# A change to a kernel

A Trainium2 kernel in raw Bass. Each change is traced through the code before it is run; then its result is given, and at the end why.

## The inputs

From the reference program:

~~~python
kernel_name = 'mk_macaron_d1_jaxref_r8_b66e17'
~~~

The reference program's inputs, by name, type and shape:

~~~text
L0_attn_x: float32 [4, 512, 128]
L0_attn_ln1_g: float32 [128]
L0_attn_ln1_b: float32 [128]
L0_attn_wq: float32 [128, 128]
L0_attn_wk: float32 [128, 128]
L0_attn_wv: float32 [128, 128]
L0_attn_wo: float32 [128, 128]
L0_attn_ln2_g: float32 [128]
L0_attn_ln2_b: float32 [128]
L0_attn_w1: float32 [128, 512]
L0_attn_w2: float32 [512, 128]
L0_ffn_router_W: float32 [128, 8]
L0_ffn_router_b: float32 [8]
L0_ffn_W1: float32 [8, 128, 512]
L0_ffn_b1: float32 [8, 512]
L0_ffn_W2: float32 [8, 512, 128]
L0_ffn_b2: float32 [8, 128]
~~~

## The kernel

This version passes the check below. Parts that the changes do not touch are left out, as marked.

~~~python
import numpy as np
import concourse.bass as bass
from concourse import mybir
from contextlib import ExitStack
P = 128
D = 128
B = 4
S = 512
TOK = B * S
T = TOK // P
GT = S // P
NG = T // GT
NE = 8
F = 512
FC = F // P
# ... lines 16 to 31 left out
MEAN_AT, RSTD_AT, TOK_AT, LG_AT = D, D + 1, D + 2, D + 4
PW = LG_AT + NE
# ... lines 34 to 50 left out
W1_AT, B1_AT, B2_AT, W2_AT, EW = 0, F, F + FC, F + FC + D, F + FC + D + FC * D
# ... lines 52 to 54 left out
def macaron_kernel(nc, x_d, g1_d, b1_d, wq_d, wk_d, wv_d, wo_d, g2_d, b2_d, w1_d, w2_d,
# ... lines 56 to 69 left out
    with ctx:
        def sb(name, shape, dt=f32):
            return ctx.enter_context(nc.sbuf_tensor(name, shape, dt))
        def sem(name):
            return ctx.enter_context(nc.semaphore(name))
        x = sb("x", [P, T, D])
        xi = sb("xi", [P, T, D])
        xn = sb("xn", [P, T, D])
        stat = sb("stat", [P, GT, 6])
# ... lines 79 to 91 left out
        w2 = sb("w2", [P, FC, D])
# ... lines 93 to 97 left out
        eb1r = sb("eb1r", [NE * FC, P])
# ... lines 99 to 101 left out
        before = sb("before", [P, P], bf16)
# ... lines 103 to 150 left out
        pay = sb("pay", [P, T, PW])
# ... lines 152 to 159 left out
        h1 = sb("h1", [P, 2, GT, D])
        h1T = sb("h1T", [D, 2, S])
        eqrq = sb("eqrq", [D, 2, 2, S])
        eq, rq = eqrq[:, 0, :, :], eqrq[:, 1, :, :]
        Xp = eqrq[:, :, :, :].rearrange("p a b s -> p (a b s)")[:, 0:UNROLL * PW].rearrange("p (u w) -> p u w", w=PW)
        phiq = sb("phiq", [D, 2, S])
        ek = sb("ek", [P, 2, GT, D])
        rk = sb("rk", [P, 2, GT, D])
        phik = sb("phik", [P, 2, GT, D])
        vx = sb("vx", [P, 2, GT, D + 1])
        KVm = sb("KVm", [P, 2, D + H])
        den = sb("den", [P, 2, GT, H])
        rden = sb("rden", [P, 2, GT, H])
        att = sb("att", [P, 2, GT, D])
        attT = sb("attT", [D, 2, S])
        level = ewc_own[:, 0:FC, 0:S // 2].bitcast(i16)
        actT = sb("actT", [P, 2, FC, S])
        ewc = [ewc_own[:, u, :] for u in range(UNROLL)]
        bank = [ctx.enter_context(nc.psum_tensor(f"bank{i}", [P, 512], f32)) for i in range(8)]
        x_in = [sem(f"x_in{g}") for g in range(NG)]
        rw_in = sem("rw_in")
        rb_in = sem("rb_in")
# ... lines 182 to 187 stand in the diff
        dve_chain = sem("dve_chain")
        ebias_ready = sem("ebias_ready")
        rwmean_ps = sem("rwmean_ps")
        rwc_ready = sem("rwc_ready")
        eb1_T = sem("eb1_T")
        stats_ready = sem("stats_ready")
        rstd_ready = sem("rstd_ready")
        shift_ready = sem("shift_ready")
        xn_ready = sem("xn_ready")
        xn_by_pool = sem("xn_by_pool")
        xn_stored = [sem(f"xn_stored{g}") for g in range(NG)]
        xnT_ps = sem("xnT_ps")
        xnT_ready = sem("xnT_ready")
        logits_ps = sem("logits_ps")
        lg_ready = sem("lg_ready")
        ex_ready = sem("ex_ready")
        oh_ready = sem("oh_ready")
        rank_ps = sem("rank_ps")
        eid_ready = sem("eid_ready")
        inq_ready = sem("inq_ready")
        sums_ready = sem("sums_ready")
        hits_ps = sem("hits_ps")
# ... lines 210 to 268 left out
        level_ready = sem("level_ready")
        act_ready = sem("act_ready")
        w2_ps = sem("w2_ps")
        x3_ready = sem("x3_ready")
        res_ready = sem("res_ready")
# ... lines 274 to 292 left out
        LN = [(kind, b) for kind in ("m0", "l", "m1") for b in range(B)]
        LN_AT = {k: i + 1 for i, k in enumerate(LN)}
        def uses(ahead):
            return len(range(ahead, NT, UNROLL))
        class Tile:
            def __init__(self, k):
                self.k, self.parity, self.slot = k, k % 2, k % RING
                self.ahead, self.round = k % UNROLL, k // UNROLL
        def load_list(eng, table, most):
            return nc.values_load_multi_w_load_instructions(
                table, [eng.engine], min_val=0, max_val=most,
                skip_runtime_bounds_check_because="the engine that makes the table clamps all of it to this range")[1]
        def within(value, most):
            return nc.s_assert_within(value, min_val=0, max_val=most, skip_runtime_bounds_check_because=
                                      "codes are clamped to 0 to 128, and 128 is taken as 127")
        def expert_of(code):
            return within(within(code - (code >> (TPE_BITS + 3)), NE * TPE - 1) >> TPE_BITS, NE - 1)
        def load_rows(eng, t, code):
            eng.dma_start(Xp[:, t.ahead, :], row_scr_v[bass.ds(code, 1), :, :].squeeze(0)).then_inc(xp_in[t.ahead], 16)
        def group_of(k):
            return [k < n for n in UPTO].index(True)
        def tiles_of(g):
            return UPTO[g] - (UPTO[g - 1] if g else 0)
        def load_w2(eng, experts):
# ... lines 317 to 322 stand in the diff
            first = k + 2 if m == 0 and k > DEEP else k + 1
            return range(first, min(NT, k + (3 if m == 0 and k >= DEEP else 2)))
        def xn_bank(m, g):
            return 0 if m else g % 2
# ... lines 327 to 333 stand in the diff
        @block.sync
        def _(sp):
            for g in range(NG):
                sp.dma_start(x[:, g * GT:(g + 1) * GT, :], x_v[:, g, :, :]).then_inc(x_in[g], 16)
            sp.dma_start(rb[:, :], rb_d.unsqueeze(0).broadcast_to([P, NE])).then_inc(rb_in, 16)
            sp.dma_start(eb1r[:, :], eb1_d.rearrange("e (c p) -> (e c) p", p=P)).then_inc(eb_in, 16)
            sp.dma_start(ew[:, :, B2_AT:W2_AT], eb2_d.unsqueeze(0).broadcast_to([P, NE, D])).then_inc(ew_in, 16)
            sp.dma_start(ew[:, :, W1_AT:W1_AT + F], ew1_d.rearrange("e p f -> p e f")).then_inc(ew_in, 16)
            load_w2(sp, range(NE - W2_BY_ACT))
            attention_weights = [(gb[:, j:j + 1], v.rearrange("(d a) -> d a", a=1))
                                 for j, v in enumerate((g1_d, b1_d, g2_d, b2_d))]
            attention_weights += [(wkv[:, 0:D], wk_d), (wkv[:, D:2 * D], wv_d), (wq[:, :], wq_d), (wo[:, :], wo_d),
                                  (w1[:, :], w1_d), (w2[:, :, :], w2_d.rearrange("(c p) d -> p c d", p=P))]
            def load_weights(t, e):
                sp.dma_start(ewc[t.ahead], ew[:, bass.ds(e, 1), 0:CW].squeeze(1)).then_inc(ewc_in[t.ahead], 16)
            def store_slots(k):
                sp.dma_start(slot_scr_v[:, k, :], ysb[:, k, :]).then_inc(y_stored[group_of(k)], 16)
            sp.wait_ge(whole_ready, 1)
            codes = load_list(sp, codei[0:1, 0:NT], NE * TPE - 1)
            sp.wait_ge(ew_in, 16 * 2)
            sp.wait_ge(ebias_ready, 1)
            for k in range(NT):
                t = Tile(k)
                if k == 1:
                    sp.wait_ge(g_in[0], 16)
                if k >= FIRST:
                    sp.wait_ge(xg_T, max(1, k - LEAD))
                if k >= UNROLL:
                    sp.wait_ge(y_ready, 1 + k - UNROLL)
                    store_slots(k - UNROLL)
                load_weights(t, expert_of(codes[k]))
            for n, k in enumerate(range(NT - UNROLL, NT)):
# ... lines 366 to 372 stand in the diff
                n = min(T * D, FILL - at)
                sp.dma_start(row_fill_v[:, at:at + n], xn[:, :, :].rearrange("p t d -> p (t d)")[:, 0:n]).then_inc(fill_done, 16)
            sp.wait_ge(list_ready, 1)
            first = load_list(sp, lists[0:1, 1, 0:FIRST], NE - 1)
            sp.wait_ge(b2_halved, 1)
            for k in range(FIRST):
                load_weights(Tile(k), first[k])
            sp.wait_ge(codes_ready, 1)
            codes = load_list(sp, lists[0:1, 0, 0:NT], CODES - 1)
            for k in range(FIRST, NT):
                t = Tile(k)
                if k == FIRST + 1:
                    for g in range(NG):
                        sp.wait_ge(scattered[g], 16 * GT)
                    for n in range(SURE, UNROLL):
                        load_rows(sp, Tile(n), codes[n])
                if k >= UNROLL:
                    sp.wait_ge(out_done[t.ahead], 16 * t.round)
                    load_rows(sp, t, codes[k])
                    sp.wait_ge(o_ready, 1 + k - UNROLL)
                sp.wait_ge(xg_T, NT + max(1, k - LEAD))
                load_weights(t, expert_of(codes[k]))
            for u in range(UNROLL):
                sp.wait_ge(out_done[u], 16 * uses(u))
        @block.gpsimd
        def _(pool):
# ... lines 399 to 446 left out
            def first_rstd(n):
                ts = slice(n * GT, (n + 1) * GT)
                pool.wait_ge(stats_ready, n + 1)
                link(g.tensor_scalar(vin[:, n % 2, :, 0:1], mv[:, ts, 1:2], 1.0, EPS, ALU.mult, ALU.add))
                g.tensor_tensor(out=rstd[:, ts, 0:1], in0=vin[:, n % 2, :, 0:1], in1=mhalf[:, :, 0:1], op=ALU.pow
                                ).then_inc(rstd_ready, 1)
            def normaliser(at):
                kind, n = LN[at]
                pool.wait_ge(stats_ready, at + 1)
                a, ts = at % 2, slice(n * GT, (n + 1) * GT)
                v = pay[:, ts, RSTD_AT:RSTD_AT + 1] if kind == "m1" else mv[:, ts, 1:2]
                g.tensor_scalar(vin[:, a, :, 0:1], v, 1.0, EPS, ALU.mult, ALU.add).then_inc(pool_chain, 1)
                chain[0] += 1
                if kind == "m1":
# ... lines 461 to 504 left out
            g.memset(pay[:, :, TOK_AT + 1:LG_AT], 0.0).then_inc(pay_ready, 1)
            g.iota(pay[:, :, TOK_AT:TOK_AT + 1].bitcast(i32).squeeze(2).rearrange("p (b j) -> p b j", j=GT),
# ... lines 507 to 540 left out
            def first_rows(b):
                pool.wait_ge(a_ready, b + 1)
                pool.wait_ge(h1T_ps, b - 1)
                for t in range(b * GT, b * GT + H1_BY_POOL):
                    last = g.tensor_scalar(h1[:, b % 2, t % GT, :], x[:, t, :], rstd[:, t, 1:2], shift[:, t, 1:2],
                                           ALU.mult, ALU.add)
                last.then_inc(h1_by_pool, 1)
            def second_rows(b):
                pool.wait_ge(rstd_ready, LN_AT["l", b])
# ... lines 550 to 553 left out
                for t in range(b * GT, (b + 1) * GT):
                    last = g.tensor_scalar(h1[:, b % 2, t % GT, :], xi[:, t, :], rstd[:, t, 0:1], shift[:, t, 0:1],
                                           ALU.mult, ALU.add)
                last.then_inc(h2_by_pool, 1)
            def residuals(b):
                if b % 2 == 0:
                    pool.wait_ge(h2_by_pool, 1 + b // 2)
                else:
                    pool.wait_ge(h2_ready, 1 + b // 2)
                g.tensor_tensor(out=xi[:, b * GT:(b + 1) * GT, :], in0=xi[:, b * GT:(b + 1) * GT, :],
                                in1=x[:, b * GT:(b + 1) * GT, :], op=ALU.add).then_inc(res_ready, 1)
            def scatter_rows(b, part=range(GT)):
                pool.wait_ge(pos_ready, b + 1)
                for j in part:
                    t = b * GT + j
                    g.indirect_dma_start(out=row_scr, out_offset=bass.IndirectOffsetOnAxis(ap=posu1[:, t:t + 1], axis=0),
                                         in_=pay[:, t, :], in_offset=None).then_inc(scattered[b], 16)
            def store_rows():
                for k in range(NT):
                    t = Tile(k)
                    pool.wait_ge(o_ready, k + 1)
                    g.indirect_dma_start(
                        out=out_rows, in_=ysb[:, k, :], in_offset=None, bounds_check=TOK - 1, oob_is_err=False,
                        out_offset=bass.IndirectOffsetOnAxis(ap=Xp[:, t.ahead, TOK_AT:TOK_AT + 1].bitcast(u32), axis=0)
                        ).then_inc(out_done[t.ahead], 16)
            move_rows()
# ... lines 580 to 586 stand in the diff
            first_rows(3)
            normaliser(LN_AT["l", 0] - 1)
            second_rows(0)
            normaliser(LN_AT["l", 1] - 1)
            residuals(0)
            normaliser(LN_AT["l", 2] - 1)
            second_rows(2)
            residuals(1)
            normaliser(LN_AT["l", 3] - 1)
            residuals(2)
            normaliser(LN_AT["m1", 0] - 1)
            residuals(B - 1)
            pool.wait_ge(fill_done, 16 * len(range(0, FILL, T * D)))
            for b in range(1, B):
                ahead_of = GT // 2 if b + 1 < B else 1
                scatter_rows(b - 1, range(ahead_of))
                normaliser(LN_AT["m1", b] - 1)
                scatter_rows(b - 1, range(ahead_of, GT))
            scatter_rows(B - 1)
            store_rows()
        @block.scalar
        def _(act):
# ... lines 609 to 624 left out
            def experts(m):
                for k in range(NT):
# ... lines 627 to 629 left out
                    for c in range(FC):
                        if k + 1 == NT and c % 2 == 0:
                            act.wait_ge(last_ps, m * FC // 2 + 1 + c // 2)
# ... lines 633 to 665 left out
            def row_hits():
                act.wait_ge(const_ready, 12)
                act.wait_ge(rf_ready, 1)
                for n, t in enumerate(range(T - ROWS_BY_ACT, T)):
                    last = A(off_row[:, n, :], rowid[:, :], ACT.Abs, scale=-1.0, bias=rf[:, t:t + 1])
                last.then_inc(off_ready, 1)
                act.wait_ge(off_ready, 1)
                for n, t in enumerate(range(T - ROWS_BY_ACT, T)):
                    A(inr[:, t, :], off_row[:, n, :], ACT.Relu, scale=minus_token1[:, t:t + 1], bias=token1[:, t:t + 1]
                      ).then_inc(inr_by_act, 1)
            act.dma_start(rw[:, :], rw_d).then_inc(rw_in, 16)
            nc.scalar.preload_act_table_set("natural_log_exp_and_others")
            for g in range(NG):
                take_xn(0, g)
            renormalise(0)
            renormalise(1)
            store_xn(0)
            store_xn(1)
            renormalise(3)
            store_xn(3)
            store_xn(POOL_ROWS)
            exponentials()
# ... lines 688 to 694 stand in the diff
                A(h1T[:, b % 2, :], bank[0][:, :], ACT.Identity, scale=gb[:, 0:1], bias=gb[:, 1:2]
                  ).then_inc(h1T_ready, 1)
            def attention_input(b):
                act.wait_ge(a_ready, b + 1)
                for t in range(b * GT, (b + 1) * GT):
                    last = A(xi[:, t, :], x[:, t, :], ACT.Identity, scale=rstd[:, t, 0:1], bias=shift[:, t, 0:1])
                last.then_inc(xi_ready, 1)
            def take_kv(b):
                s = b % 2
                act.wait_ge(k_ps, b + 1)
                A(ek[:, s, :, :], bank[3][:, :].rearrange("p (t d) -> p t d", d=D), ACT.Exp)
                A(rk[:, s, :, :], bank[3][:, :].rearrange("p (t d) -> p t d", d=D), ACT.Relu).then_inc(k_out, 1)
                act.wait_ge(v_ps, b + 1)
                A(vx[:, s, :, 0:D], bank[4][:, :].rearrange("p (t d) -> p t d", d=D), ACT.Copy).then_inc(v_out, 1)
            def take_q(b, attention=None):
                s = b % 2
                act.wait_ge(q_ps, b + 1)
                A(eq[:, s, :], bank[2][:, :], ACT.Exp)
                if attention is not None:
                    take_att(attention)
                A(rq[:, s, :], bank[2][:, :], ACT.Relu).then_inc(q_out, 1)
            def normal2(b):
                act.wait_ge(rstd_ready, LN_AT["l", b])
                for t in range(b * GT, (b + 1) * GT):
                    last = A(h1[:, b % 2, t % GT, :], xi[:, t, :], ACT.Identity, scale=rstd[:, t, 0:1], bias=shift[:, t, 0:1])
# ... lines 720 to 726 left out
            def lookup(b, chunks=range(FC)):
                for c in chunks:
                    act.wait_ge(level_ready, b * FC + c + 1)
# ... lines 730 to 762 left out
            lookup(1, range(2, FC))
# ... lines 764 to 766 left out
            lookup(2, range(2, FC))
            lookup(3, range(2))
            take_xn(1, 1)
            lookup(3, range(2, FC))
            take_xn(1, 2)
            take_last_xn()
            nc.scalar.preload_act_table(ACT.Exp)
            act.wait_ge(codes_ready, 1)
            codes = load_list(act, lists[0:1, 0, 0:SURE], CODES - 1)
            for g in range(NG - 1):
                act.wait_ge(scattered[g], 16 * GT)
            for k in range(SURE):
                load_rows(act, Tile(k), codes[k])
            experts(1)
        @block.tensor
        def _(pe):
            mm = nc.tensor.matmul
            def keep_warm(n):
                for _ in range(n):
                    mm(bank[2][:, :], ones_bf[:, :], bc(ones_bf[:, :].unsqueeze(1), [P, 4, P]), start=True, stop=True)
            pe.wait_ge(const_ready, 2)
            keep_warm(5)
            def turn_xn(m, g):
# ... lines 790 to 806 stand in the diff
                                             pay[:, T - GT + j, 0:D], ident[:, :])
                if j % 2 == 1:
                    turned.then_inc(xnT_ps, 1)
            def logits_last(n):
                pe.wait_ge(xnT_ready, 2 * NG + n)
                if n == 0:
                    pe.wait_ge(pos_ready, NG - 1)
                for j in range(2 * n, 2 * n + 2):
                    last = mm(bank[5][:, j * NE:(j + 1) * NE], xnT[:, T - GT + j, :], rwc[:, :], start=True, stop=True)
                if n == 1:
                    last.then_inc(logits_ps, 1)
            def logits(m, g):
                pe.wait_ge(xnT_ready, m * NG + g + 1)
                pe.wait_ge(rwc_ready, 1)
                if m == 1 and g >= 1:
                    pe.wait_ge(pos_ready, g)
                at = 0 if m else g % 2 * GT
                for j in range(GT):
                    last = mm(bank[logits_bank(m, g)][:, (at + j) * NE:(at + j + 1) * NE], xnT[:, g * GT + j, :], rwc[:, :], start=True, stop=True)
                last.then_inc(logits_ps, 1)
            def ranks():
                R = bank[3]
                pe.wait_ge(oh_ready, picks(0, 0))
# ... lines 830 to 923 left out
            def experts(m, e):
# ... lines 925 to 931 left out
                def up(k):
# ... lines 933 to 935 left out
                    for c in range(FC):
# ... lines 937 to 942 left out
                def down(k):
# ... lines 944 to 949 left out
                    for c in range(FC):
                        last = mm(bank[4 + t.parity][:, 0:D], hT[:, t.slot, c * P:(c + 1) * P],
                                  ew[:, bass.ds(e[k], 1), W2_AT + c * D:W2_AT + (c + 1) * D].squeeze(1), start=c == 0, stop=c == FC - 1)
# ... lines 953 to 961 left out
                        up(n)
                    if m == 0 and k + 1 == NT:
                        turn_first()
                    down(k)
            turn_xn(0, 0)
            pe.wait_ge(rw_in, 16)
            mm(bank[4][:, 0:NE], avg[:, :], rw[:, :], start=True, stop=True).then_inc(rwmean_ps, 1)
            turn_xn(0, 1)
            for g in range(NG):
                if g + 2 < NG:
                    turn_xn(0, g + 2)
                if g < 2:
                    keep_warm(1)
                logits(0, g)
                if g == 1:
                    pe.wait_ge(eb_in, 16)
                    nc.tensor.transpose(bank[7][:, 0:NE * FC], eb1r[:, :], ident[0:NE * FC, 0:NE * FC]).then_inc(eb1_T, 1)
            ranks()
            tile_list()
            keep_warm(5)
            pe.wait_ge(eid_ready, 1)
            e = load_list(pe, eid[0:1, 0:NT], NE - 1)
# ... lines 984 to 990 stand in the diff
                    pe.wait_ge(h1_by_dve, 2)
                else:
                    pe.wait_ge(h1_by_pool, b - 1)
                    pe.wait_ge(h1_ready, b)
                for j in range(GT):
                    last = nc.tensor.transpose(bank[0][:, j * P:(j + 1) * P], h1[:, b % 2, j, :], ident[:, :])
                last.then_inc(h1T_ps, 1)
            def keys_values(b):
                pe.wait_ge(h1T_ready, b + 1)
                if b >= 1:
                    pe.wait_ge(v_out, b)
                for bk, at, done in ((3, 0, k_ps), (4, D, v_ps)):
                    if b == 0 and bk == 4:
                        pe.wait_ge(y_ready, NT)
                    for j in range(GT):
                        last = mm(bank[bk][:, j * D:(j + 1) * D], h1T[:, b % 2, j * P:(j + 1) * P],
                                  wkv[:, at:at + D], start=True, stop=True)
                    last.then_inc(done, 1)
            def queries(b):
                if b >= 1:
                    pe.wait_ge(q_out, b)
                mm(bank[2][:, :], wq[:, :], h1T[:, b % 2, :], start=True, stop=True).then_inc(q_ps, 1)
# ... lines 1013 to 1027 left out
                              phiq[:, s, j * P:(j + 1) * P], KVm[:, s, :], start=True, stop=True)
                last.then_inc(num_ps, 1)
            def turn_att(b):
                pe.wait_ge(att_ready, b + 1)
                for j in range(GT):
                    last = nc.tensor.transpose(bank[1][:, j * P:(j + 1) * P], att[:, b % 2, j, :], ident[:, :])
                last.then_inc(attT_ps, 1)
            def project(b):
                pe.wait_ge(attT_ready, b + 1)
                for j in range(GT):
                    last = mm(bank[6][:, j * P:(j + 1) * P], attT[:, b % 2, j * P:(j + 1) * P], wo[:, :],
                              start=True, stop=True)
                last.then_inc(wo_ps, 1)
            def turn2(b):
                if b % 2 == 0:
                    pe.wait_ge(h2_by_pool, 1 + b // 2)
                else:
                    pe.wait_ge(h2_ready, 1 + b // 2)
                if b >= 1:
                    pe.wait_ge(h2T_ready, b)
                for j in range(GT):
                    last = nc.tensor.transpose(bank[0][:, j * P:(j + 1) * P], h1[:, b % 2, j, :], ident[:, :])
# ... lines 1050 to 1055 stand in the diff
                        pe.wait_ge(level_ready, n - FC + 1)
                    mm(hidden_bank(c)[:, :], w1[:, c * P:(c + 1) * P], h1T[:, b % 2, :], start=True, stop=True
# ... lines 1058 to 1064 stand in the diff
                        logits(1, b - 1)
                    if j == GT - 1 and b >= 1:
                        ranks1(b - 1)
# ... lines 1068 to 1077 stand in the diff
                queries(b)
                if b == 0:
                    turn1(1)
                    sum_kv(b)
                else:
                    turn_att(b - 1)
                    sum_kv(b)
                    project(b - 1)
                    if b + 1 < B:
                        turn1(b + 1)
                    else:
                        turn2(0)
                numerators(b)
            up2(0, range(3))
            turn_att(B - 1)
            turn2(1)
            project(B - 1)
            up2(0, range(3, FC))
            up2(1)
            turn2(2)
            down2(0)
            turn2(3)
            for b in range(1, B):
                if b + 1 < B:
# ... lines 1102 to 1119 left out
        def _(dve):
            chain = [0]
            v = nc.vector
            def link(ins):
                chain[0] += 1
                ins.then_inc(dve_chain, 1)
                dve.wait_ge(dve_chain, chain[0])
            def later(ins):
                chain[0] += 1
                ins.then_inc(dve_chain, 1)
                return chain[0]
            def statistics(kind, n, src, at=mv):
                for j in range(GT):
                    last = v.bn_stats(stat[:, j, :], src[:, n * GT + j, :])
                link(last)
                for j in range(GT):
                    last = v.bn_aggr(at[:, n * GT + j, :], stat[:, j, :])
                last.then_inc(stats_ready, 1)
                dve.wait_ge(stats_ready, LN_AT[kind, n])
            def pick(m, g, n=1):
                ts, nt = slice(g * GT, (g + n) * GT), n * GT
                lg_at = pay[:, ts, LG_AT:PW] if m else lg[:, ts, :]
                scale = pay[:, ts, RSTD_AT:RSTD_AT + 1] if m else rstd[:, ts, 0:1]
                dve.wait_ge(logits_ps, m * NG + g + n)
                dve.wait_ge(rstd_ready, LN_AT[f"m{m}", g + n - 1])
                link(v.tensor_tensor(out=lg_at,
                                     in0=bank[logits_bank(m, g)][:, 0:nt * NE].rearrange("p (t e) -> p t e", e=NE),
                                     in1=bc(scale, [P, nt, NE]), op=ALU.mult))
                link(v.tensor_tensor(out=lg_at, in0=lg_at,
                                     in1=bc(rb[:, :].unsqueeze(1), [P, nt, NE]), op=ALU.add))
                link(v.tensor_reduce(lmax[:, ts], lg_at, AX, ALU.max))
                v.tensor_tensor(out=lg_at, in0=lg_at, in1=bc(lmax[:, ts].unsqueeze(2), [P, nt, NE]),
                                op=ALU.subtract).then_inc(lg_ready, 1)
                dve.wait_ge(lg_ready, picks(m, g))
                if m == 0 and g == 0:
                    dve.wait_ge(const_ready, 3)
                link(v.scalar_tensor_tensor(out=key[:, ts, :], in0=lg_at, scalar=0.0,
                                            in1=bc(prefer[:, :].unsqueeze(1), [P, nt, NE]),
                                            op0=ALU.is_ge, op1=ALU.mult))
                link(v.tensor_reduce(kmax[:, ts], key[:, ts, :], AX, ALU.max))
                v.tensor_tensor(out=oh[:, ts, :], in0=key[:, ts, :], in1=bc(kmax[:, ts].unsqueeze(2), [P, nt, NE]),
                                op=ALU.is_equal).then_inc(oh_ready, 1)
            def gates():
                dve.wait_ge(ex_ready, 1)
                link(v.tensor_reduce(psum_e[:, :], ex[:, :, :], AX, ALU.add))
# ... lines 1165 to 1178 left out
            def route():
# ... lines 1180 to 1184 left out
                v.tensor_scalar(tcol[:, :], bank[5][0:NV, 0:1], MAGIC, MAGIC, ALU.add, ALU.subtract).then_inc(tcol_ready, 1)
# ... lines 1186 to 1189 left out
                pos_done = later(v.tensor_reduce(pos[:, :], v3[:, :, :], AX, ALU.add))
# ... lines 1191 to 1193 left out
                dve.wait_ge(dve_chain, pos_done)
                link(v.tensor_scalar(qf[:, :], pos[:, :], 1.0 / P, -0.498046875, ALU.mult, ALU.add))
                qf_done = later(v.tensor_scalar(qf[:, :], qf[:, :], MAGIC, MAGIC, ALU.add, ALU.subtract))
                dve.wait_ge(dve_chain, qf_done)
                v.scalar_tensor_tensor(out=rf[:, :], in0=qf[:, :], scalar=-float(P), in1=pos[:, :],
                                       op0=ALU.mult, op1=ALU.add).then_inc(rf_ready, 1)
# ... lines 1200 to 1211 left out
                link(v.tensor_reduce(ktok[:, :], kq[:, :, :], AX, ALU.add))
                v.scalar_tensor_tensor(out=posu[:, :], in0=ktok[:, :], scalar=float(P), in1=rf[:, :],
                                       op0=ALU.mult, op1=ALU.add).then_inc(posu_ready, 1)
                gates()
            def place(b):
                ts = slice(b * GT, (b + 1) * GT)
                R = bank[5][:, GT * NE:2 * GT * NE].rearrange("p (t e) -> p t e", e=NE)
                dve.wait_ge(rank1_ps, b + 1)
                link(v.tensor_tensor(out=v3[:, ts, :], in0=R, in1=oh[:, ts, :], op=ALU.mult))
                with nc.allow_low_precision(reason="a sum of one whole number below 2 to the 14 and zeros"):
                    v.tensor_reduce(posu1[:, ts], v3[:, ts, :], AX, ALU.add).then_inc(pos_ready, 1)
                if b + 1 < NG:
                    with nc.allow_low_precision(reason="sums of up to 16 ones"):
                        v.tensor_reduce(ohsum[:, :], oh[:, 0:(b + 1) * GT, :].rearrange("p t e -> p e t"), AX, ALU.add
                                        ).then_inc(ohsum_ready, 1)
# ... lines 1227 to 1229 left out
            def list_tiles():
                dve.wait_ge(counts_ps, 2)
                v.tensor_scalar(tcol1[:, :], bank[4][0:NV1, 0:1], MAGIC, MAGIC, ALU.add, ALU.subtract).then_inc(tcol_ready, 1)
# ... lines 1233 to 1239 left out
            def experts(m):
# ... lines 1241 to 1244 left out
                def take_y(k):
                    t = Tile(k)
                    dve.wait_ge(y_ps, m * NT + 1 + t.k)
                    if m == 0:
                        v.tensor_tensor(out=ysb[:, t.k, :], in0=bank[4 + t.parity][:, 0:D],
                                        in1=ewc[t.ahead][:, B2_AT:W2_AT], op=ALU.add).then_inc(y_ready, 1)
                    else:
                        dve.wait_ge(dve_chain, rest_done[k])
                        v.scalar_tensor_tensor(out=ysb[:, k, :], in0=bank[4 + t.parity][:, 0:D],
                                               scalar=gate1[:, k:k + 1], in1=ysb[:, k, :], op0=ALU.mult, op1=ALU.add
                                               ).then_inc(o_ready, 1)
                def normal(k):
# ... lines 1257 to 1260 left out
                    v.tensor_scalar(Xg[:, t.ahead, :], Xp[:, t.ahead, 0:D], Xp[:, t.ahead, MEAN_AT:MEAN_AT + 1],
                                    Xp[:, t.ahead, RSTD_AT:RSTD_AT + 1], ALU.subtract, ALU.mult).then_inc(xg_ready, 1)
                rest_done = {}
                def rest_of_rows(k):
                    t = Tile(k)
                    dve.wait_ge(ex1_ready, k + 1)
                    link(v.tensor_reduce(sum1[:, k:k + 1], ex1[:, t.ahead, :], AX, ALU.add))
                    link(v.reciprocal(gate1[:, k:k + 1], sum1[:, k:k + 1]))
                    rest_done[k] = later(v.scalar_tensor_tensor(
                        out=ysb[:, k, :], in0=ewc[t.ahead][:, B2_AT:W2_AT], scalar=gate1[:, k:k + 1],
                        in1=Xp[:, t.ahead, 0:D], op0=ALU.mult, op1=ALU.add))
# ... lines 1272 to 1293 left out
            def take_back(tiles):
                g = tiles[0] // GT
                dve.wait_ge(yb_pair[tiles[0] // 2], 16 * len(tiles))
                for t in tiles:
                    x_done = v.scalar_tensor_tensor(out=x[:, t, :], in0=Yg[:, t, :], scalar=gate[:, t:t + 1],
                                                    in1=x[:, t, :], op0=ALU.mult, op1=ALU.add)
                link(x_done)
                for t in tiles:
                    stat_done = v.bn_stats(stat[:, t % GT, :], x[:, t, :])
# ... lines 1303 to 1305 left out
            def first_variances(b):
                ts = slice(b * GT, (b + 1) * GT)
                for j in range(GT):
                    last = v.bn_aggr(mv[:, b * GT + j, :], stat[:, j, :])
                link(last)
                v.tensor_scalar(avar[:, ts, 0:1], mv[:, ts, 1:2], 1.0, EPS, ALU.mult, ALU.add).then_inc(a_var, 1)
                v.tensor_scalar(avar[:, ts, 1:2], mv[:, ts, 1:2], 1.0 + EPS, EPS * EPS, ALU.mult, ALU.add).then_inc(a_var, 1)
            def first_statistics(b):
                for j in range(GT):
                    last = v.bn_stats(stat[:, j, :], x[:, b * GT + j, :])
                link(last)
                first_variances(b)
            def finish_rstd(b):
# ... lines 1319 to 1323 left out
                link(v.scalar_tensor_tensor(out=rstd[:, ts, :], in0=astep[:, :, :], scalar=1.5, in1=aguess[:, ts, :],
                                            op0=ALU.add, op1=ALU.mult))
                v.scalar_tensor_tensor(out=shift[:, ts, :], in0=rstd[:, ts, :], scalar=-1.0,
                                       in1=bc(mv[:, ts, 0:1], [P, GT, 2]), op0=ALU.mult, op1=ALU.mult).then_inc(a_ready, 1)
            def first_batch_rows():
                dve.wait_ge(a_ready, 1)
                for t in range(GT // 2, GT):
                    last = v.tensor_scalar(h1[:, 0, t, :], x[:, t, :], rstd[:, t, 1:2], shift[:, t, 1:2], ALU.mult, ALU.add)
                last.then_inc(h1_by_dve, 1)
            def combine(g):
                dve.wait_ge(yb_in[g], 16 * GT)
                for t in range(g * GT, (g + 1) * GT):
                    last = v.scalar_tensor_tensor(out=x[:, t, :], in0=Yg[:, t, :], scalar=gate[:, t:t + 1],
                                                  in1=x[:, t, :], op0=ALU.mult, op1=ALU.add)
# ... lines 1338 to 1342 left out
            for i in range(NG):
                last = v.tensor_reduce(sums[:, i, :], ident[:, 0:(NG - i) * GT * NE].rearrange("p (t e) -> p e t", e=NE),
                                       AX, ALU.add)
# ... lines 1346 to 1356 left out
            pick(0, 0, 2)
            first_shift(2)
            dve.wait_ge(eb1_T, 1)
            v.tensor_copy(ew[:, :, B1_AT:B2_AT], bank[7][:, 0:NE * FC].rearrange("p (e c) -> p e c", c=FC)
                          ).then_inc(ebias_ready, 1)
            pick(0, 2, 2)
# ... lines 1363 to 1365 left out
            def phi(dst, e, r, done):
                v.scalar_tensor_tensor(out=dst, in0=e, scalar=1.0, in1=r, op0=ALU.min, op1=ALU.add).then_inc(done, 1)
            def second_batch_rows():
                dve.wait_ge(a_ready, 2)
                for t in range(GT, 2 * GT):
                    last = v.tensor_scalar(h1[:, 1, t - GT, :], x[:, t, :], rstd[:, t, 1:2], shift[:, t, 1:2],
                                           ALU.mult, ALU.add)
# ... lines 1373 to 1390 left out
            def divide(b):
# ... lines 1392 to 1394 left out
                for j in range(2):
                    last = v.tensor_scalar(den[:, s, 2 * j:2 * j + 2, :], nd[j][:, :, D:D + H], 1e-6, None, ALU.add)
# ... lines 1397 to 1405 left out
            def residual(b):
                dve.wait_ge(wo_ps, b + 1)
                dve.wait_ge(xi_ready, b + 1)
                xb = xi[:, b * GT:(b + 1) * GT, :]
                v.tensor_tensor(out=xb, in0=bank[6][:, :].rearrange("p (t d) -> p t d", d=D), in1=xb, op=ALU.add
                                ).then_inc(x2_ready, 1)
            def begin2(b):
                dve.wait_ge(x2_ready, b + 1)
                statistics("l", b, xi)
            def quantise(b, chunks=range(FC)):
                for c in chunks:
                    n = b * FC + c
                    dve.wait_ge(u_ps, n + 1)
                    if b >= 1:
                        dve.wait_ge(act_ready, n - FC + 1)
                    v.tensor_scalar(level[:, c, :], hidden_bank(c)[:, :], -float(HALF), HALF - 1.0, ALU.max, ALU.min
                                    ).then_inc(level_ready, 1)
# ... lines 1423 to 1431 left out
            finish_rstd(2)
            mask_kv(1)
            phi_q(1)
            residual(0)
            combine(3)
            first_statistics(3)
            divide(1)
            phi_k(2)
            finish_rstd(3)
            mask_kv(2)
            phi_q(2)
            residual(1)
            begin2(0)
            divide(2)
            phi_k(3)
            begin2(1)
            mask_kv(3)
            phi_q(3)
            residual(2)
            begin2(2)
            divide(3)
            quantise(0, range(3))
# ... lines 1454 to 1460 stand in the diff
                    place(b - 1)
                dve.wait_ge(w2_ps, b + 1)
                dve.wait_ge(res_ready, b + 1)
                v.tensor_tensor(out=pay[:, b * GT:(b + 1) * GT, 0:D],
                                in0=bank[6 + b % 2][:, :].rearrange("p (t d) -> p t d", d=D),
# ... lines 1466 to 1489 stand in the diff
            list_tiles()
            experts(1)
_INS = ['L0_attn_x', 'L0_attn_ln1_g', 'L0_attn_ln1_b', 'L0_attn_wq', 'L0_attn_wk', 'L0_attn_wv', 'L0_attn_wo',
        'L0_attn_ln2_g', 'L0_attn_ln2_b', 'L0_attn_w1', 'L0_attn_w2', 'L0_ffn_router_W', 'L0_ffn_router_b',
        'L0_ffn_W1', 'L0_ffn_b1', 'L0_ffn_W2', 'L0_ffn_b2']
_OUTS = [((B, S, D), 'float32')]
def kernel(**inputs):
    import numpy as _np
    import concourse.bacc as _bacc
    from concourse import mybir as _mybir
    from concourse.bass_utils import run_bass_kernel_spmd as _run
    nc = _bacc.Bacc("TRN2", target_bir_lowering=False, num_devices=1)
    arrays, args = {}, []
    for name in _INS:
        a = _np.ascontiguousarray(inputs[name])
        arrays[f"in_{name}_dram"] = a
        args.append(nc.dram_tensor(f"in_{name}_dram", a.shape, _mybir.dt.from_np(a.dtype), kind="ExternalInput").ap())
    for i, (shape, dtype) in enumerate(_OUTS):
        dt = _mybir.dt.from_np(_np.dtype(dtype))
        args.append(nc.dram_tensor(f"out_{i}_dram", shape, dt, kind="ExternalOutput").ap())
    macaron_kernel(nc, *args)
    r = _run(nc, [arrays], core_ids=[0])
    got = tuple(r.results[0][f"out_{i}_dram"] for i in range(len(_OUTS)))
    return got[0]
~~~

## The check

Each version is built for the chip and then run in the instruction-level simulator with its race detector on. The run must end, and the outputs must be finite and agree with the reference within bounds. A version can fail by a data race, a semaphore race, a deadlock, NaN or inf, wrong values, a read of memory that it has not written, or a refusal by the build. The simulator fills memory that was never written with NaN and refuses most reads of bytes that still belong to an earlier tile. The race detector takes semaphore waits and drains, with what follows from them, as order. Queue order serves between TensorE's matmuls and transposes, except in the row-tile case below; on another engine it does not order a compute instruction's write after an earlier compute instruction's read, whatever the distance. It also counts as data races, when nothing orders them, two engines on one PSUM bank and 32-partition quadrant, reads included; two matmuls from different row tiles of one tiling mode into one bank and quadrant; and two Pool instructions in which different Q7 cores both read or both write the same 16 partitions, the cores being counted from each operand's start partition. A wait on an engine's compute instruction covers its earlier compute instructions. Most reads of SBUF or PSUM bytes last written under another tensor's name are refused, padding included.

## Change 1, to the kernel above

~~~diff
--- before.py
+++ after.py
@@ -182,6 +182,7 @@
         whole_ready = sem("whole_ready")
         eb_in = sem("eb_in")
         w_in = sem("w_in")
+        ffw_in = sem("ffw_in")
         ew_in = sem("ew_in")
         const_ready = sem("const_ready")
         pool_chain = sem("pool_chain")
@@ -317,6 +318,8 @@
             for e in experts:
                 eng.dma_start(ew[:, e, W2_AT:EW].rearrange("p (c d) -> p c d", d=D),
                               ew2_d[e, :, :].rearrange("(c p) d -> p c d", p=P)).then_inc(w2_in, 16)
+        def x3_count(b, j):
+            return b + 1 if b < B - 2 else B - 1 + (b - (B - 2)) * GT + j
         def up_bank(k, c):
             return bank[6] if k + 1 == NT and c >= FC // 2 else bank[(2, 3, 7)[k % 3]]
         def ups_before_down(m, k):
@@ -327,7 +330,9 @@
         def hidden_bank(c):
             return bank[(2, 3, 4, 1)[c]]
         def row_bank(b, j):
-            return bank[(7, 6, 1, 3)[j]] if b + 1 == B else bank[6 + b % 2]
+            if b + 2 < B:
+                return bank[6 + b % 2]
+            return bank[((6, 7, 2, 4), (7, 6, 1, 3))[b - (B - 2)][j]]
         def logits_bank(m, g):
             return 5 if m or g < 2 else 6
         block = ctx.enter_context(nc.Block(no_gpsimd_drain=True))
@@ -366,7 +371,7 @@
                 sp.wait_ge(y_ready, 1 + k)
                 store_slots(k)
                 for out, src in attention_weights[2 * n:2 * n + 2]:
-                    sp.dma_start(out, src).then_inc(w_in, 16)
+                    sp.dma_start(out, src).then_inc(w_in if n < 4 else ffw_in, 16)
             sp.wait_ge(fill_ready, FILL_PARTS)
             sp.wait_ge(yb_in[NG - 1], 16 * GT)
             for at in range(0, FILL, T * D):
@@ -580,7 +585,7 @@
             for b in range(B):
                 for j in range(GT):
                     bring_back(b, j)
-            pool.wait_ge(w_in, 16 * 10)
+            pool.wait_ge(w_in, 16 * 8)
             g.tensor_scalar(gb[:, 2:4], gb[:, 2:4], 10.0, None, ALU.mult).then_inc(gb_ready, 1)
             first_rows(2)
             g.tensor_scalar(ew[:, :, B1_AT:W2_AT], ew[:, :, B1_AT:W2_AT], 0.5, None, ALU.mult).then_inc(b2_halved, 1)
@@ -688,7 +693,7 @@
             row_hits()
             load_w2(act, range(NE - W2_BY_ACT, NE))
             experts(0)
-            act.wait_ge(w_in, 16 * 10)
+            act.wait_ge(w_in, 16 * 8)
             act.wait_ge(ones_ready, 1)
             def norm1(b):
                 act.wait_ge(h1T_ps, b + 1)
@@ -790,17 +795,18 @@
                 if m == 0:
                     pe.wait_ge(x_in[g], 16)
                 else:
-                    pe.wait_ge(x3_ready, g + 1)
                     pe.wait_ge(h2T_ready, B)
                 if g >= 2 - m:
                     pe.wait_ge(xnT_ready, m * NG + g - 1 + m)
                 for j in range(GT):
                     t = g * GT + j
+                    if m == 1:
+                        pe.wait_ge(x3_ready, x3_count(g, j))
                     last = nc.tensor.transpose(bank[xn_bank(m, g)][:, j * P:(j + 1) * P],
                                                pay[:, t, 0:D] if m else x[:, t, :], ident[:, :])
                 last.then_inc(xnT_ps, 1)
             def turn_last(j):
-                pe.wait_ge(x3_ready, NG + j)
+                pe.wait_ge(x3_ready, x3_count(B - 1, j))
                 if j == 0:
                     pe.wait_ge(xnT_ready, 2 * NG - 1)
                 turned = nc.tensor.transpose(bank[0 if j < 2 else 4][:, j * P:(j + 1) * P],
@@ -984,7 +990,7 @@
             sources()
             keep_warm(11)
             experts(0, e)
-            pe.wait_ge(w_in, 16 * 10)
+            pe.wait_ge(w_in, 16 * 8)
             keep_warm(2)
             def turn1(b):
                 if b == 1:
@@ -1050,6 +1056,8 @@
                 last.then_inc(h2T_ps, 1)
             def up2(b, chunks=range(FC)):
                 pe.wait_ge(h2T_ready, b + 1)
+                if b == 0 and chunks[0] == 0:
+                    pe.wait_ge(ffw_in, 16 * 2)
                 for c in chunks:
                     n = b * FC + c
                     if b >= 1:
@@ -1058,7 +1066,7 @@
                        ).then_inc(u_ps, 1)
             def down2(b):
                 if b >= 2:
-                    pe.wait_ge(x3_ready, 3 if b + 1 == B else b - 1)
+                    pe.wait_ge(x3_ready, x3_count(B - 2, GT - 1) if b + 1 == B else x3_count(b - 2, GT - 1))
                 pe.wait_ge(act_ready, (b + 1) * FC)
                 for j in range(GT):
                     if j == 1 and b >= 1:
@@ -1068,10 +1076,12 @@
                         if b + 1 == B:
                             turn_last(0)
                             turn_last(1)
+                    if b + 2 == B and j >= 2:
+                        pe.wait_ge(level_ready, (B - 1) * FC + (1, 3)[j - 2])
                     for c in range(FC):
                         last = mm(row_bank(b, j)[:, j * P:(j + 1) * P], actT[:, b % 2, c, j * P:(j + 1) * P],
                                   w2[:, c, :], start=c == 0, stop=c == FC - 1)
-                    if j + 1 == GT or b + 1 == B:
+                    if j + 1 == GT or b + 2 >= B:
                         last.then_inc(w2_ps, 1)
             for b in range(B):
                 keys_values(b)
@@ -1454,7 +1464,7 @@
             residual(3)
             begin2(3)
             quantise(0, range(3, FC))
-            for b in range(B - 1):
+            for b in range(B - 2):
                 quantise(b + 1)
                 if b >= 1:
                     pick(1, b - 1)
@@ -1466,24 +1476,34 @@
                                 in1=xi[:, b * GT:(b + 1) * GT, :], op=ALU.add).then_inc(x3_ready, 1)
                 dve.wait_ge(x3_ready, b + 1)
                 statistics("m1", b, pay[:, :, 0:D], pay[:, :, MEAN_AT:RSTD_AT + 1])
-            def last_rows(j):
-                t = T - GT + j
-                dve.wait_ge(w2_ps, B + j)
-                v.tensor_tensor(out=pay[:, t, 0:D], in0=row_bank(B - 1, j)[:, j * P:(j + 1) * P], in1=xi[:, t, :], op=ALU.add
+            def row_tile(b, j):
+                t = b * GT + j
+                dve.wait_ge(w2_ps, x3_count(b, j))
+                v.tensor_tensor(out=pay[:, t, 0:D], in0=row_bank(b, j)[:, j * P:(j + 1) * P], in1=xi[:, t, :], op=ALU.add
                                 ).then_inc(x3_ready, 1)
-                dve.wait_ge(x3_ready, B + j)
+                dve.wait_ge(x3_ready, x3_count(b, j))
                 return later(v.bn_stats(stat[:, j, :], pay[:, t, 0:D]))
+            def row_statistics(b, stats_done):
+                dve.wait_ge(dve_chain, stats_done)
+                for j in range(GT):
+                    last = v.bn_aggr(pay[:, b * GT + j, MEAN_AT:RSTD_AT + 1], stat[:, j, :])
+                last.then_inc(stats_ready, 1)
+                dve.wait_ge(stats_ready, LN_AT["m1", b])
+            quantise(B - 1)
+            dve.wait_ge(res_ready, B - 1)
+            row_tile(B - 2, 0)
+            pick(1, NG - 3)
+            row_tile(B - 2, 1)
+            row_tile(B - 2, 2)
+            place(NG - 3)
+            row_statistics(B - 2, row_tile(B - 2, 3))
             dve.wait_ge(res_ready, B)
-            last_rows(0)
+            row_tile(B - 1, 0)
             pick(1, NG - 2)
-            last_rows(1)
+            row_tile(B - 1, 1)
             place(NG - 2)
-            last_rows(2)
-            dve.wait_ge(dve_chain, last_rows(3))
-            for j in range(GT):
-                last = v.bn_aggr(pay[:, T - GT + j, MEAN_AT:RSTD_AT + 1], stat[:, j, :])
-            last.then_inc(stats_ready, 1)
-            dve.wait_ge(stats_ready, LN_AT["m1", B - 1])
+            row_tile(B - 1, 2)
+            row_statistics(B - 1, row_tile(B - 1, 3))
             pick(1, NG - 1)
             take_hits()
             place(NG - 1)
~~~

### Trace

1. The diff, hunk by hunk.
 - A new semaphore `ffw_in`.
 - `x3_count(b, j)` is new: b=0 gives 1, b=1 gives 2, b=2 gives 3..6, b=3 gives 7..10.
 - `row_bank`: b=0 in bank 6, b=1 in bank 7, b=2 in 6,7,2,4, b=3 in 7,6,1,3.
 - SP: weight loads with n < 4 count on `w_in`, the rest on `ffw_in`.
 - Pool, ACT and PE wait for `w_in` 16*8 in place of 16*10.
 - `turn_xn` and `turn_last` take their `x3_ready` values from `x3_count`.
 - `up2` gains a wait on `ffw_in`.
 - `down2`: new `x3_ready` values, new `level_ready` waits for b=2, and `w2_ps` raised per row tile for b=2.
 - DVE: the loop is one trip shorter. Batch 2 goes by `row_tile`, interleaved with `pick(1, 1)` and `place(1)`.

2. Weight counts. `attention_weights` has four `gb` columns, two halves of `wkv`, `wq`, `wo`, `w1`, `w2`: ten entries. The slice `2*n:2*n+2` with n=0..3 covers the first eight, and n=4 covers `w1` and `w2`. So `w_in` ends at 128 and `ffw_in` at 32. The earlier wait for 160 shows that n=4 exists. Each wait takes the full total of its semaphore, so partial increments from several DMAs cannot meet it early; that matches the Trainium skill's DMA page.

3. Who reads `w1` and `w2`? `up2(0, range(3))` has `chunks[0] == 0` and waits for 32 before its first matmul. All later `up2` and `down2` calls follow on the same PE queue, and the waiting sequencer holds them. `wkv`, `wq`, `wo` and `gb` are among the eight.

4. What else did 16*10 give? The n=4 loads followed `sp.wait_ge(y_ready, 1 + k)` with k=NT-UNROLL+4, so the old wait implied `y_ready` NT-UNROLL+5. The new one implies only a smaller count. Can PE overwrite the last tile's bank 4 or 5 while DVE still reads it in `take_y`? After the wait, PE writes bank 2 (`keep_warm`), bank 3, then bank 4. Before bank 4 stands `if b == 0 and bk == 4: pe.wait_ge(y_ready, NT)`. Bank 5 can only come after that, since `keys_values(0)` opens the attention loop. Banks 2 and 3 were hidden banks of the experts. The last `down` multiplies `hT`, which ACT makes from them, so ACT's reads precede it. Closed.

5. Pool halves `ew[:, :, B1_AT:W2_AT]`, and SP's `load_weights(NT-1)` DMA reads that region. Is it still ordered? `first_rows(2)` stands before the halving and waits for `a_ready` 3. DVE raises that in `finish_rstd(2)`, after `experts(0)` and its last `take_y`, whose `y_ps` needs the tile's `ewc` to have landed. The order holds without `w_in`. The `gb[:, 2:4]` multiply needs only its own loads, which 128 covers, and `norm1` reads other columns.

6. Count of `w2_ps`. `down2(0)` and `down2(1)` raise one each: 1, 2. For b=2, `b + 2 >= B` is 4 >= 4, so each j raises: 3,4,5,6. For b=3: 7,8,9,10. `row_tile` waits for `x3_count(b, j)`, the same numbers. DVE raises `x3_ready` 1, 2, then 3..6, then 7..10, and the waits after each use the same numbers. `turn_last(j)` waits for 7+j, the tile that it transposes.

7. Order of `up2(3)` against `down2(2)`: PE's tail loop is partly left out. In the passing code DVE ran `quantise(3)`, which needs `u_ps` 16, before `pick(1, 1)`. `down2(2)` reaches `ranks1(1)`, whose result depends on that pick, so `up2(3)` must come earlier. `turn_xn(1, 1)` must likewise precede `logits(1, 1)`, whose wait is `xnT_ready` 6.

8. PSUM in `down2(2)`.
 - j=0, bank 6: last read by DVE for batch 0. The wait is `x3_count(0, 3)` = 1. Closed.
 - j=1, bank 7: last read for batch 1, which needs `x3_ready` 2, yet `down2(2)` waits only for 1. Is that a bank race? Before the j=1 matmuls comes `logits(1, 1)`, and PE had to pass `turn_xn(1, 1)` with `pe.wait_ge(x3_ready, x3_count(1, j))`, which is 2. The DVE read of bank 7 is complete by then.
 - j=2, bank 2: `up2(3)` chunk 0 is there, read by `quantise(3)` with n=12. The wait is 12+1 = 13, the count after that instruction.
 - j=3, bank 4: chunk 2, n=14, wait 12+3 = 15. Right.

9. PSUM in `down2(3)`. The wait is `x3_count(2, 3)` = 6, so all four reads of batch 2 are done, banks 6 and 7 included. Banks 1 and 3 held chunks 3 and 1 of `up2(3)`; `act_ready` 16 implies `level_ready` 16. `turn_last(2)` and `turn_last(3)` use bank 4 after `x3_ready` 9 and 10. A `keep_warm` between `down2(2)` and DVE's read of bank 2 would conflict, but no printed line shows one, and the tail is left out.

10. Accumulation. Each row tile has its own start at c=0 and four uninterrupted matmuls. By the Trainium skill's PSUM page, a start clears the written-bits of the whole bank but not the data, so finished columns in a shared bank stay valid.

11. Deadlock walk for batch 2. DVE ends `quantise(3)`, whose last wait is `act_ready` 12 from `lookup(2)`. `row_tile(2, 0)` needs `w2_ps` 3, which PE gives before `logits(1, 1)`. PE then waits for `xnT_ready` 6; ACT's `take_xn(1, 1)` stands after `lookup(3, range(2))`, which needs `level_ready` 14, already raised. `pos_ready` 1 came from `place(0)`. DVE's `pick(1, 1)` needs `rstd_ready` 10; Pool gives it after `stats_ready` 10 and `pos_ready` 1. PE passes j=1 and j=2 (`w2_ps` 4, 5), then `ranks1(1)` uses the pick, `place(1)` takes it, and j=3 gives 6. No cycle.

12. Walk for batch 3. `turn_xn(1, 2)` waits for 3..6, all raised without `down2(3)`. Pool's `scatter_rows(1)` needs `pos_ready` 2 from `place(1)`, and `normaliser` needs `stats_ready` 11 from `row_statistics(2)`. Both precede `pick(1, 2)`, which waits for their result. No cycle.

13. DVE hazards. `stat[:, 0, :]` is rewritten by `row_tile(2, 0)` after `statistics("m1", 1)` waited on its `bn_aggr` through `stats_ready`. Likewise `row_tile(3, 0)` follows the wait in `row_statistics(2)`. `bn_stats` reads `pay` after the `x3_ready` wait. The last `later` count is waited for before `bn_aggr` and covers the three earlier ones. `link` keeps `chain[0]` consistent across `pick` and `place`. `xi` of batch 2 needs three residuals: `res_ready` B-1 = 3.

14. Reuse of `actT`: slot 1 is rewritten by `lookup(3)` after `down2(1)`. `w2_ps` keeps the values 1 and 2 for batches 0 and 1, and the guard, `lookup(3)`'s wait for `level_ready` 13, is met by `quantise(3)`, behind DVE's wait for `w2_ps` 2, so it still holds.

15. Weighing. No printed line gives a race, a cycle or a wrong count. The riskiest new access is the j=1 matmul of `down2(2)` into bank 7, closed by `turn_xn(1, 1)`'s wait for `x3_count(1, j)`. What remains are unseen waits on `w_in`, or a `keep_warm` in PE's tail. The forecast is a pass.

Verdict before the run: it passes the check (chance of passing: 84 in 100).

### Result

The version passed the check. It also gave the right result on a Trainium2 chip.

## Why change 1 passed

A near version failed with a data race:

~~~text
PsumBankConflict: PSUM bank conflict (core 0): PE WRITE(bank6) and the earlier DVE READ(bank6) both use PSUM bank 6, partitions 0-31, and nothing orders them: the earlier instruction is DVE instruction #325 and engine PE is only synchronized with DVE instructions through #322.
Prior Instruction I-5051 : DVE TensorTensor wait:S[w2_ps]>=3 out=[dt.float32@pay_set+1120:[[2240, 128], [1, 128]]] in=[dt.float32@bank6_set:[[512, 128], [1, 128]], dt.float32@xi_set+1024:[[2048, 128], [1, 128]]] op=AluOpType.add  update:S[x3_ready]++1
[cut]
~~~

From that version to this one:

~~~diff
--- before.py
+++ after.py
@@ -183,4 +183,5 @@
         eb_in = sem("eb_in")
         w_in = sem("w_in")
+        ffw_in = sem("ffw_in")
         ew_in = sem("ew_in")
         const_ready = sem("const_ready")
@@ -330,5 +331,7 @@
             return bank[(2, 3, 4, 1)[c]]
         def row_bank(b, j):
-            return bank[(7, 6, 1, 3)[j]] if b + 1 == B else bank[6 + b % 2]
+            if b + 2 < B:
+                return bank[6 + b % 2]
+            return bank[((6, 7, 2, 4), (7, 6, 1, 3))[b - (B - 2)][j]]
         def logits_bank(m, g):
             return 5 if m or g < 2 else 6
@@ -369,5 +372,5 @@
                 store_slots(k)
                 for out, src in attention_weights[2 * n:2 * n + 2]:
-                    sp.dma_start(out, src).then_inc(w_in, 16)
+                    sp.dma_start(out, src).then_inc(w_in if n < 4 else ffw_in, 16)
             sp.wait_ge(fill_ready, FILL_PARTS)
             sp.wait_ge(yb_in[NG - 1], 16 * GT)
@@ -583,5 +586,5 @@
                 for j in range(GT):
                     bring_back(b, j)
-            pool.wait_ge(w_in, 16 * 10)
+            pool.wait_ge(w_in, 16 * 8)
             g.tensor_scalar(gb[:, 2:4], gb[:, 2:4], 10.0, None, ALU.mult).then_inc(gb_ready, 1)
             first_rows(2)
@@ -691,5 +694,5 @@
             load_w2(act, range(NE - W2_BY_ACT, NE))
             experts(0)
-            act.wait_ge(w_in, 16 * 10)
+            act.wait_ge(w_in, 16 * 8)
             act.wait_ge(ones_ready, 1)
             def norm1(b):
@@ -988,5 +991,5 @@
             keep_warm(11)
             experts(0, e)
-            pe.wait_ge(w_in, 16 * 10)
+            pe.wait_ge(w_in, 16 * 8)
             keep_warm(2)
             def turn1(b):
@@ -1054,4 +1057,6 @@
             def up2(b, chunks=range(FC)):
                 pe.wait_ge(h2T_ready, b + 1)
+                if b == 0 and chunks[0] == 0:
+                    pe.wait_ge(ffw_in, 16 * 2)
                 for c in chunks:
                     n = b * FC + c
@@ -1072,4 +1077,6 @@
                             turn_last(0)
                             turn_last(1)
+                    if b + 2 == B and j >= 2:
+                        pe.wait_ge(level_ready, (B - 1) * FC + (1, 3)[j - 2])
                     for c in range(FC):
                         last = mm(row_bank(b, j)[:, j * P:(j + 1) * P], actT[:, b % 2, c, j * P:(j + 1) * P],
~~~

The riskiest part is batch 2. `down2(2)` now raises `w2_ps` after each row tile, so DVE's `row_tile(2, 0)` can read while PE goes on to j=1. `row_bank` keeps them apart: batch 2 uses banks 6, 7, 2, 4, one per tile.

The near version sent all four tiles to `bank[6 + b % 2]`, bank 6. Its message names DVE's TensorTensor waiting for `w2_ps` >= 3, with output offset 1120 = 8 × 140 (`PW`) and `xi` offset 1024 = 8 × 128. That is t=8, batch 2, j=0. The PE instruction's own line is cut from the message; it is likely the j=1 matmul, PE's next printed write to bank 6 after it raises `w2_ps` to 3. The rule that two engines on one bank and quadrant must be ordered, reads included, comes from the check, the message and the PSUM page.

The spread needs guards for the earlier readers. Banks 2 and 4 held chunks 0 and 2 of `up2(3)`, and the new `level_ready` waits for 13 and 15 cover `quantise(3)`'s reads of them. Bank 7's batch 1 read is covered because `logits(1, 1)` needs `xnT_ready` 6, which depends on `turn_xn(1, 1)` after `x3_ready` 2. Dropping a guard: not run. In the kernel before the change, `w2_ps` rose only after j=3 of batch 2, so one bank was safe.

The trace in hindsight. The forecast was right. Step 8 decided it: it gives each new bank its earlier reader and the count that closes it (1, 2, 13, 15), which recount correctly. The trace never states the overlap inside batch 2, DVE on tile j while PE writes tile j+1; it lists four different banks in step 1 but does not say why they must differ. Steps 4, 7 and 11 lean partly on left-out lines: who reads the expert hidden banks, where `turn_xn(1, 1)` is called, and `normaliser`'s rest. The pass settles, for the simulator's schedule and detector, the doubts about a `keep_warm` in PE's tail and unseen `w_in` waits; the correct chip run is separate evidence.

To carry over. When a completion count on matmul groups is made finer so that another engine reads earlier, check that the next group writes a different PSUM bank or first waits for that read, and that each newly used bank's earlier reader is covered by a wait.
